# A change to a kernel

A Trainium2 kernel in Tile. Each change is traced through the code before it is run; then its result is given, and at the end why.

## The inputs

The reference program's inputs, by name, type and shape:

~~~text
x: float32 [8, 512, 512]
ctx_1024: float32 [8, 77, 512]
L0_xattn_Wq: float32 [512, 512]
L0_xattn_bq: float32 [512]
L0_xattn_Wk: float32 [512, 512]
L0_xattn_bk: float32 [512]
L0_xattn_Wv: float32 [512, 512]
L0_xattn_bv: float32 [512]
L0_xattn_Wo: float32 [512, 512]
L0_xattn_bo: float32 [512]
L0_ffn_ln1_weight: float32 [512]
L0_ffn_ln1_bias: float32 [512]
L0_ffn_ln2_weight: float32 [512]
L0_ffn_ln2_bias: float32 [512]
L0_ffn_qkv_weight: float32 [768, 512]
L0_ffn_proj_weight: float32 [512, 512]
L0_ffn_router_weight: float32 [512, 8]
L0_ffn_moe_w1: float32 [8, 512, 1024]
L0_ffn_moe_w2: float32 [8, 1024, 512]
~~~

## The kernel

This version passes the check below.

~~~python
from contextlib import ExitStack
import concourse.bass as bass
import concourse.tile as tile
from concourse import mybir
from concourse._compat import with_exitstack
from concourse.masks import make_identity
F32 = mybir.dt.float32
FR = mybir.dt.float32r
I32 = mybir.dt.int32
AF = mybir.ActivationFunctionType
ALU = mybir.AluOpType
AX = mybir.AxisListType
PSUM = bass.MemoryType.PSUM
DRAM = bass.MemoryType.DRAM
P = 128
D = 512
C = D // P
S = 8
L = 512
NB = L // P
NT = S * NB
SK = 77
HPC = 4
HK = HPC * SK
KCH = 103
KOFF = (0, 103, 205)
G = 4
QKV = 768
QH = QKV // 2
LATE = 32
SOON = 2
E = 8
F = 1024
FC = F // P
CAP = 1280
J = CAP // P
EPS = 1e-5
SCALE = 32.0 ** -0.5
NEG = -1.0e30
ZW = D + E
@with_exitstack
def xattn_moe_kernel(
    ctx: ExitStack,
    tc: tile.TileContext,
    x, ctxT, Wq, bq, Wk, bk, Wv, bv, Wo, bo,
    ln1w, ln1b, ln2w, ln2b, qkvT, projT, router, w1, w2, out,
):
    nc = tc.nc
    v, act, gp, pe = nc.vector, nc.scalar, nc.gpsimd, nc.tensor
    const = ctx.enter_context(tc.tile_pool(name="const", bufs=1))
    dram = ctx.enter_context(tc.tile_pool(name="dram", bufs=1, space=DRAM))
    zbuf = dram.tile([S * L, ZW], F32, name="zbuf")
    xbbuf = dram.tile([S * L, D], F32, name="xbbuf")
    obuf = dram.tile([S, P, C, 2, L], F32, name="obuf")
    vbuf = dram.tile([S, SK, 2, D], F32, name="vbuf")
    ident = const.tile([P, P], F32, name="ident")
    make_identity(nc, ident)
    ones_f = const.tile([P, P], F32, name="ones_f")
    gp.memset(ones_f, 1.0)
    ones = const.tile([P, P], FR, name="ones")
    v.tensor_copy(ones, ones_f)
    before_f = const.tile([P, P], F32, name="before_f")
    gp.affine_select(
        out=before_f, in_=ones_f, pattern=[[1, P]], compare_op=ALU.is_gt, fill=0.0,
        base=0, channel_multiplier=-1,
    )
    before = const.tile([P, P], FR, name="before")
    v.tensor_copy(before, before_f)
    mhalf = const.tile([P, 2, NB], F32, name="mhalf")
    gp.memset(mhalf, -0.5)
    vecs = []
    def vec(ap, name):
        t = const.tile([P, C], F32, name=name)
        vecs.append((t, ap))
        return t
    bq_s, bk_s = vec(bq, "bq_s"), vec(bk, "bk_s")
    l1w, l1b = vec(ln1w, "l1w"), vec(ln1b, "l1b")
    l2w, l2b = vec(ln2w, "l2w"), vec(ln2b, "l2b")
    gidx = const.tile([P, E * J], I32, name="gidx")
    sidx = const.tile([P, E * J], I32, name="sidx")
    cnt = const.tile([P, E], I32, name="cnt")
    def passes(out, hi_l, lo_l, hi_r, lo_r, first, last, pin=False):
        ins = pe.matmul(out, hi_l, hi_r, start=first, stop=False)
        if pin:
            tc.keep_in_program_order(ins)
        pe.matmul(out, hi_l, lo_r, start=False, stop=False)
        pe.matmul(out, lo_l, hi_r, start=False, stop=last)
    def split(hi, lo, src, hi_eng, lo_eng):
        (hi_eng.copy if hi_eng is act else hi_eng.tensor_copy)(hi, src)
        lo_eng.tensor_tensor(lo, src, hi, ALU.subtract)
    def minus_mean_r(pool, mv, r):
        t = pool.tile(list(r.shape), F32, name="nmr")
        gp.tensor_tensor(t, mv[:, :, 0:1].rearrange("p t o -> p (t o)"), r, ALU.mult)
        gp.tensor_scalar(t, t, -1.0, None, ALU.mult)
        return t
    def load_weight(raws, hi, lo, w, n, tag="raw"):
        for c in range(C):
            raw = raws.tile([P, QKV], F32, name="raw", tag=tag)
            nc.sync.dma_start(out=raw[:, 0:n], in_=w[c * P : (c + 1) * P, :])
            split(hi[:, c, :], lo[:, c, :], raw[:, 0:n], act, v)
    with ExitStack() as st1:
        px = st1.enter_context(tc.tile_pool(name="a_x", bufs=2))
        pxt = st1.enter_context(tc.tile_pool(name="a_xt", bufs=2))
        pwq = st1.enter_context(tc.tile_pool(name="a_wq", bufs=1))
        pkt = st1.enter_context(tc.tile_pool(name="a_kt", bufs=1))
        pd0 = st1.enter_context(tc.tile_pool(name="a_d0", bufs=1))
        wts = st1.enter_context(tc.tile_pool(name="a_w", bufs=1))
        ps_t = st1.enter_context(tc.tile_pool(name="a_ps_t", bufs=2, space=PSUM))
        wq_h = pwq.tile([P, C, D], FR, name="wq_h")
        wq_l = pwq.tile([P, C, D], FR, name="wq_l")
        identr = wts.tile([P, P], FR, name="identr")
        v.tensor_copy(identr, ident)
        cmask_f = wts.tile([P, HPC, SK], F32, name="cmask_f")
        gp.memset(cmask_f, 0.0)
        gp.affine_select(
            out=cmask_f, in_=cmask_f, pattern=[[0, HPC], [-1, SK]], compare_op=ALU.is_ge,
            fill=NEG, base=0, channel_multiplier=1,
        )
        cmask = wts.tile([P, HK], FR, name="cmask")
        v.tensor_copy(cmask, cmask_f.rearrange("p j k -> p (j k)"))
        bo_s = pkt.tile([P, D], F32, name="bo_s")
        kT = pkt.tile([P, C, S * SK], F32, name="kT")
        kdiag = [
            p.tile([P, 2, C, HPC, SK], FR, name=f"kdiag{i}") for i, p in enumerate((pd0, wts))
        ]
        vdiag = [
            p.tile([KCH, 2, 3, C, P], FR, name=f"vdiag{i}") for i, p in enumerate((pd0, wts))
        ]
        for t in kdiag:
            gp.memset(t.bitcast(F32), 0.0)
        for t in vdiag:
            gp.memset(t.bitcast(F32), 0.0)
        xs, xTs, qs, pTs, scs = {}, {}, {}, {}, {}
        def load_x(s):
            x4 = px.tile([P, NB, D], F32, name="x4")
            nc.sync.dma_start(
                out=x4, in_=x[s * L : (s + 1) * L, :].rearrange("(t p) d -> p t d", p=P)
            )
            xs[s] = [x4]
        def stats_x(s, t):
            if t == 0:
                xs[s].append(px.tile([P, NB, 2], F32, name="mv"))
            st = px.tile([P, 6], F32, name="st")
            v.bn_stats(st, xs[s][0][:, t, :])
            v.bn_aggr(xs[s][1][:, t, :], st)
        def norm_x(s):
            mv = xs[s].pop()
            r = px.tile([P, NB], F32, name="r")
            gp.tensor_scalar(r, mv[:, :, 1:2].rearrange("p t o -> p (t o)"), EPS, None, ALU.add)
            gp.tensor_tensor(r, r, mhalf[:, 0, :], ALU.pow)
            xs[s] += [r, minus_mean_r(px, mv, r)]
            xTs[s] = pxt.tile([P, 2, C, L], FR, name="xT")
        def transpose_x(s, t):
            x4, r, nmr = xs[s]
            xn = px.tile([P, D], F32, name="xn")
            gp.tensor_scalar(
                xn, x4[:, t, :], r[:, t : t + 1], nmr[:, t : t + 1], ALU.mult, ALU.add
            )
            tps = ps_t.tile([P, C, P], F32, name="tp")
            for c in range(C):
                pe.transpose(tps[:, c, :], xn[:, c * P : (c + 1) * P], ident)
            ts = slice(t * P, (t + 1) * P)
            split(xTs[s][:, 0, :, ts], xTs[s][:, 1, :, ts], tps, act, v)
            gp.tensor_tensor(x4[:, t, :], x4[:, t, :], bo_s, ALU.add)
            if t == NB - 1:
                nc.sync.dma_start(
                    out=xbbuf[s * L : (s + 1) * L, :].rearrange("(t p) d -> p t d", p=P), in_=x4
                )
        with ExitStack() as st0:
            kp = st0.enter_context(tc.tile_pool(name="k_w", bufs=1))
            kr = st0.enter_context(tc.tile_pool(name="k_r", bufs=4))
            kv2 = st0.enter_context(tc.tile_pool(name="k_v", bufs=2))
            ps_k = st0.enter_context(tc.tile_pool(name="k_ps", bufs=2, space=PSUM))
            ps_v = st0.enter_context(tc.tile_pool(name="k_psv", bufs=2, space=PSUM))
            wk_h = kp.tile([P, C, D], FR, name="wk_h")
            wk_l = kp.tile([P, C, D], FR, name="wk_l")
            ct_h = kp.tile([P, C, S * SK], FR, name="ct_h")
            ct_l = kp.tile([P, C, S * SK], FR, name="ct_l")
            wv_h = kp.tile([P, C, D], FR, name="wv_h")
            wv_l = kp.tile([P, C, D], FR, name="wv_l")
            def take(hi, lo, src, n, c):
                raw = kr.tile([P, S * SK], F32, name="raw")
                nc.sync.dma_start(out=raw[:, 0:n], in_=src[c * P : (c + 1) * P, :])
                split(hi[:, c, :], lo[:, c, :], raw[:, 0:n], act, v)
            for c in range(C):
                take(ct_h, ct_l, ctxT, S * SK, c)
                take(wk_h, wk_l, Wk, D, c)
            for c in range(C):
                take(wv_h, wv_l, Wv, D, c)
            for t, ap in vecs:
                nc.sync.dma_start(out=t, in_=ap)
            bv_s = kp.tile([P, D], F32, name="bv_s")
            nc.sync.dma_start(out=bv_s, in_=bv.partition_broadcast(P))
            nc.sync.dma_start(out=bo_s, in_=bo.partition_broadcast(P))
            load_x(0)
            for c in range(C):
                take(wq_h, wq_l, Wq, D, c)
            load_x(1)
            for m2 in range(C // 2):
                ms = (2 * m2, 2 * m2 + 1)
                kps = {m: ps_k.tile([P, 2, 512], F32, name="kps") for m in ms}
                for c in range(C):
                    for m in ms:
                        ws = slice(m * P, (m + 1) * P)
                        for h in range(2):
                            cols = slice(h * HK, (h + 1) * HK)
                            passes(
                                kps[m][:, h, 0:HK], wk_h[:, c, ws], wk_l[:, c, ws],
                                ct_h[:, c, cols], ct_l[:, c, cols], c == 0, c == C - 1,
                            )
                for m in ms:
                    act.activation(
                        kT[:, m, :].rearrange("p (h n) -> p h n", h=2), kps[m][:, :, 0:HK],
                        AF.Identity, bias=bk_s[:, m : m + 1],
                    )
            for s in range(S):
                vps = ps_v.tile([SK, D], F32, name="vps")
                ks = slice(s * SK, (s + 1) * SK)
                for c in range(C):
                    passes(
                        vps, ct_h[:, c, ks], ct_l[:, c, ks], wv_h[:, c, :], wv_l[:, c, :],
                        c == 0, c == C - 1,
                    )
                raw = kr.tile([P, S * SK], F32, name="raw")
                vf = raw[:SK, 0:D]
                v.tensor_tensor(vf, vps, bv_s[:SK, :], ALU.add)
                vr = kv2.tile([SK, 2, D], FR, name="vr")
                split(vr[:, 0, :], vr[:, 1, :], vf, act, gp)
                nc.sync.dma_start(out=vbuf[s], in_=vr.bitcast(F32))
        p5, p4, p2, p3 = (
            st1.enter_context(tc.tile_pool(name=f"a_{n}", bufs=n, reuse_waits="tile"))
            for n in (5, 4, 2, 3)
        )
        ps_s = st1.enter_context(tc.tile_pool(name="a_ps_s", bufs=2, space=PSUM, reuse_waits="tile"))
        ps_m = st1.enter_context(tc.tile_pool(name="a_ps_m", bufs=2, space=PSUM, reuse_waits="tile"))
        def keys(s, j):
            kd = kdiag[s % 2]
            rows = slice(32 * j, 32 * j + 32)
            split(
                kd[rows, 0, :, j, :], kd[rows, 1, :, j, :],
                kT[rows, :, s * SK : (s + 1) * SK], act, gp,
            )
        def values(s):
            vd = vdiag[s % 2]
            for i in range(3):
                for j in range(HPC):
                    own = max(KOFF[i], i * KCH)
                    a, b = max(own, j * SK), min(KOFF[i] + KCH, (j + 1) * SK)
                    if a < b:
                        for hl in range(2):
                            nc.sync.dma_start(
                                out=vd[a - KOFF[i] : b - KOFF[i], hl, i, :, 32 * j : 32 * j + 32]
                                .bitcast(F32),
                                in_=vbuf[s, a - j * SK : b - j * SK, hl, :].rearrange(
                                    "k (c d) -> k c d", c=C
                                )[:, :, 32 * j : 32 * j + 32],
                            )
        def queries(s, m):
            qps = ps_m.tile([P, L], F32, name="mm")
            ws = slice(m * P, (m + 1) * P)
            for c in range(C):
                passes(
                    qps, wq_h[:, c, ws], wq_l[:, c, ws], xTs[s][:, 0, c, :], xTs[s][:, 1, c, :],
                    c == 0, c == C - 1,
                )
            q = p5.tile([P, 2, L], FR, name="q")
            act.activation(q[:, 0, :], qps, AF.Identity, bias=bq_s[:, m : m + 1])
            v.scalar_tensor_tensor(
                q[:, 1, :], qps, bq_s[:, m : m + 1], q[:, 0, :], ALU.add, ALU.subtract
            )
            qs[s, m] = q
        def scores(s, c, tp):
            q, kd = qs[s, c], kdiag[s % 2]
            kc = [kd[:, hl, c, :, :].rearrange("p j k -> p (j k)") for hl in range(2)]
            sps = ps_s.tile([P, 2, 512], F32, name="sps")
            for k in range(2):
                t = 2 * tp + k
                ts = slice(t * P, (t + 1) * P)
                if t == 0:
                    pe.matmul(sps[:, k, 0:HK], identr, cmask, start=True, stop=False)
                passes(sps[:, k, 0:HK], q[:, 0, ts], q[:, 1, ts], kc[0], kc[1], t > 0, True)
            sv = sps[:, :, 0:HK].rearrange("p k (j n) -> p k j n", n=SK)
            mx = p3.tile([P, 2, HPC], F32, name="mx")
            v.tensor_reduce(mx, sv, AX.X, ALU.max)
            gp.tensor_scalar(mx, mx, -SCALE, None, ALU.mult)
            sc = p4.tile([P, 2, HPC, SK], F32, name="sc")
            sm = p4.tile([P, 2, HPC], F32, name="sm")
            for k in range(2):
                for j in range(HPC):
                    act.activation(
                        sc[:, k, j, :], sps[:, k, j * SK : (j + 1) * SK], AF.Exp,
                        bias=mx[:, k, j : j + 1], scale=SCALE,
                        accum_out=sm[:, k, j : j + 1] if tp else None,
                    )
            scs[s, c, tp] = sc, sm
        def normalise_p(s, c, tp):
            sc, sm = scs[s, c, tp]
            if tp == 0:
                v.tensor_reduce(sm, sc, AX.X, ALU.add)
            v.reciprocal(sm, sm)
            gp.tensor_tensor(
                sc, sc, sm.unsqueeze(3).to_broadcast([P, 2, HPC, SK]), ALU.mult
            )
        def transpose_p(s, c, tp):
            if tp == 0:
                pTs[s, c] = p2.tile([KCH, 2, 3, L], FR, name="pT")
            pT, sc = pTs[s, c], scs.pop((s, c, tp))[0]
            for k in range(2):
                t = 2 * tp + k
                scf = sc[:, k, :, :].rearrange("p j n -> p (j n)")
                tps = ps_t.tile([P, C, P], F32, name="tp")
                for i in range(3):
                    pe.transpose(tps[:KCH, i, :], scf[:, KOFF[i] : KOFF[i] + KCH], ident)
                ts = slice(t * P, (t + 1) * P)
                split(pT[:, 0, :, ts], pT[:, 1, :, ts], tps[:KCH, 0:3, :], act, v)
        def attend(s, c):
            pT, vd = pTs.pop((s, c)), vdiag[s % 2]
            ops = ps_m.tile([P, L], F32, name="mm")
            for i in range(3):
                passes(
                    ops, vd[:, 0, i, c, :], vd[:, 1, i, c, :], pT[:, 0, i, :], pT[:, 1, i, :],
                    i == 0, i == 2,
                )
            o = p3.tile([P, 2, L], FR, name="o")
            split(o[:, 0, :], o[:, 1, :], ops, act, v)
            nc.sync.dma_start(out=obuf[s, :, c, :, :], in_=o.bitcast(F32))
        def unit(h):
            return h // 8, h // 2 % 4, h % 2
        H = S * C * 2
        for h in range(-14, H + 3):
            if 0 <= h < H:
                scores(*unit(h))
            if 0 <= h - 1 < H:
                normalise_p(*unit(h - 1))
            if 0 <= h - 2 < H:
                transpose_p(*unit(h - 2))
            if 0 <= h - 3 < H and h % 2 == 0:
                attend(*unit(h - 3)[:2])
            for s in range(S):
                d = h - 8 * s
                if d == -14 and s > 1:
                    load_x(s)
                if -12 <= d < -8:
                    stats_x(s, d + 12)
                if d == -9:
                    norm_x(s)
                if -8 <= d < -4:
                    transpose_x(s, d + 8)
                if -6 <= d < -2:
                    keys(s, d + 6)
                if d == -3:
                    values(s)
                if d in (-4, -2, 0, 2):
                    queries(s, d // 2 + 2)
    with ExitStack() as st2:
        def pool(name, bufs, **kw):
            return st2.enter_context(
                tc.tile_pool(name=name, bufs=bufs, reuse_waits="tile", **kw)
            )
        p4 = pool("b_4", 4)
        pwo = pool("b_wo", 1)
        pwqkv = pool("b_wqkv", 1)
        pot = pool("b_ot", 2)
        pz = pool("b_z", 2)
        psm = pool("b_sm", 2)
        pres = pool("b_res", 10)
        pq = pool("b_q", 3)
        pkv = pool("b_kv", 2)
        p3 = pool("b_3", 3)
        wp = pool("b_w", 1)
        p1 = pool("b_1", 1)
        p2 = pool("b_2", 2)
        phid = pool("b_hid", 9)
        ps_t = pool("b_ps_t", 2, space=PSUM)
        ps_m = pool("b_ps_m", 4, space=PSUM)
        ps_r = pool("b_ps_r", 1, space=PSUM)
        ps_i = pool("b_ps_i", 1, space=PSUM)
        wo_h = pwo.tile([P, C, D], FR, name="wo_h")
        wo_l = pwo.tile([P, C, D], FR, name="wo_l")
        load_weight(p4, wo_h, wo_l, Wo, D, "pr")
        def in_columns(b):
            t = pz.tile([P, D], F32, name="z").rearrange("p (c n) -> p c n", c=C)
            v.tensor_copy(t, b.unsqueeze(2).to_broadcast([P, C, P]))
            return t
        bc = in_columns(l1b)
        wqkv_h = pwqkv.tile([P, C, QKV], FR, name="wqkv_h")
        wqkv_l = pwqkv.tile([P, C, QKV], FR, name="wqkv_l")
        bps = [ps_m.tile([P, D], F32, name="mm") for _ in range(2)]
        for c in range(C):
            raw = p4.tile([P, QKV], F32, name="raw", tag="pr")
            nc.sync.dma_start(out=raw, in_=qkvT[c * P : (c + 1) * P, :])
            act.activation(wqkv_h[:, c, :], raw, AF.Copy, scale=l1w[:, c : c + 1])
            v.scalar_tensor_tensor(
                wqkv_l[:, c, :], raw, l1w[:, c : c + 1], wqkv_h[:, c, :], ALU.mult, ALU.subtract
            )
            for h in range(2):
                pe.matmul(
                    bps[h][:, 0:QH], bc[:, c, :], raw[:, h * QH : (h + 1) * QH],
                    start=(c == 0), stop=(c == C - 1),
                )
        qb = pwqkv.tile([64, 2, QH], FR, name="qb")
        gp.memset(qb.bitcast(F32), 0.0)
        for h in range(2):
            hi = p4.tile([P, QH], FR, name="hi", tag="pr")
            v.tensor_copy(hi[0:64, :], bps[h][0:64, 0:QH])
            v.tensor_copy(qb[0:1, h, :], bps[h][0:1, 0:QH])
            v.tensor_tensor(qb[32:33, h, :], bps[h][32:33, 0:QH], hi[32:33, :], ALU.subtract)
        taken = wp.tile([P, E], FR, name="taken")
        gp.memset(taken.bitcast(F32), 0.0)
        idps = ps_i.tile([P, E * J], F32, name="idps")
        wpr_h = wp.tile([P, C, D], FR, name="wpr_h")
        wpr_l = wp.tile([P, C, D], FR, name="wpr_l")
        wrt = wp.tile([P, C, E], F32, name="wrt")
        rb = wp.tile([P, E], F32, name="rb")
        lsb = wp.tile([P, S, NB, E], F32, name="lsb")
        tok1 = wp.tile([P, S, NB], F32, name="tok1")
        first = wp.tile([P, NB, E], F32, name="first")
        ebase = wp.tile([P, NB, E], F32, name="ebase")
        col = wp.tile([P, P], F32, name="col")
        def prepare_later_steps():
            load_weight(p4, wpr_h, wpr_l, projT, D, "pr")
            nc.sync.dma_start(out=wrt, in_=router.rearrange("(c p) d -> p c d", p=P))
            bps = ps_r.tile([P, NB, E], F32, name="lps")
            bc = in_columns(l2b)
            for c in range(C):
                pe.matmul(
                    bps[:, 0, :], bc[:, c, :], wrt[:, c, :], start=(c == 0), stop=(c == C - 1)
                )
            v.tensor_copy(rb, bps[:, 0, :])
            for c in range(C):
                v.tensor_scalar(wrt[:, c, :], wrt[:, c, :], l2w[:, c : c + 1], None, ALU.mult)
            tok_i = wp.tile([P, S, NB], I32, name="tok_i")
            gp.iota(tok_i, pattern=[[L, S], [P, NB]], base=1, channel_multiplier=1)
            v.tensor_copy(tok1, tok_i)
            int8s = wp.tile([P, NB, E], I32, name="int8s")
            gp.iota(int8s, pattern=[[0, NB], [-1, E]], base=E, channel_multiplier=0)
            v.tensor_copy(first, int8s)
            v.tensor_scalar(ebase, first, -float(CAP), float(E * CAP), ALU.mult, ALU.add)
            col_i = wp.tile([P, P], I32, name="col_i")
            gp.iota(col_i, pattern=[[1, P]], base=0, channel_multiplier=0)
            v.tensor_copy(col, col_i)
        def transposed(src):
            tps = ps_t.tile([P, C, P], F32, name="tp")
            for c in range(C):
                ins = pe.transpose(tps[:, c, :], src[:, c * P : (c + 1) * P], ident)
                if c == 0:
                    tc.keep_in_program_order(ins)
            return tps
        HS = S // 2
        tiles = [(s, 0) for s in range(HS)]
        for t in range(NB - 1):
            for s in range(HS):
                tiles += [(HS + s, t), (s, t + 1)]
        tiles += [(HS + s, NB - 1) for s in range(HS)]
        def late(k):
            return LATE <= k
        kvs = {}
        ress, hids, zs, qs, scs, aos, z2s, mvs, rs = ({} for _ in range(9))
        def add_stats(key, k, ps, dst):
            if k % 2 == 0:
                mvs[key, k // 2] = psm.tile([P, 2, 2], F32, name=f"mv{key}")
            mv = mvs[key, k // 2][:, k % 2, :]
            if not late(k):
                v.scalar_tensor_tensor(
                    dst, ps, 1.0, dst, ALU.mult, ALU.add, accum_out=mv[:, 0:1]
                )
            else:
                pe.matmul(ps, ident, dst, start=False, stop=True)
                act.activation(dst, ps, AF.Copy, accum_out=mv[:, 0:1])
            v.tensor_scalar(mv[:, 0:1], mv[:, 0:1], -1.0 / D, None, ALU.mult)
            act.activation(ps, dst, AF.Square, bias=mv[:, 0:1], accum_out=mv[:, 1:2])
        def load(k):
            s, t = tiles[k]
            r0 = s * L + t * P
            res = pres.tile([P, D], F32, name="res")
            nc.sync.dma_start(out=res, in_=xbbuf[r0 : r0 + P, :])
            oT = pot.tile([P, C, 2, P], FR, name="oT")
            nc.sync.dma_start(out=oT.bitcast(F32), in_=obuf[s, :, :, :, t * P : (t + 1) * P])
            ress[k] = res, oT
        def cross_out(k):
            res, oT = ress[k]
            wps = ps_m.tile([P, D], F32, name="mm")
            for c in range(C):
                passes(
                    wps, oT[:, c, 0, :], oT[:, c, 1, :], wo_h[:, c, :], wo_l[:, c, :],
                    c == 0, c == C - 1 and not late(k), c == 0,
                )
            add_stats(1, k, wps, res)
        def norm1(u):
            mv = mvs.pop((1, u))
            var = mv[:, :, 1:2].rearrange("p t o -> p (t o)")
            r = psm.tile([P, 2, 2], F32, name="r")
            gp.tensor_scalar(r[:, 0, :], var, 1.0 / D, EPS, ALU.mult, ALU.add)
            gp.tensor_scalar(r[:, 1, :], var, (1.0 + EPS) / D, EPS * EPS, ALU.mult, ALU.add)
            gp.tensor_tensor(r, r, mhalf[:, :, 0:2], ALU.pow)
            nmr = psm.tile([P, 2, 2], F32, name="nmr1")
            mean = mv[:, :, 0:1].rearrange("p t o -> p o t")
            gp.tensor_tensor(nmr, r, mean.to_broadcast([P, 2, 2]), ALU.mult)
            rs[1, u] = r, nmr
        def norm_z(k):
            r, nmr = rs[1, k // 2]
            u = k % 2
            hid = phid.tile([P, D], F32, name="hid")
            z = pz.tile([P, D], F32, name="z")
            for i, dst in ((1, z), (0, hid)):
                act.activation(
                    dst, ress[k][0], AF.Identity, bias=nmr[:, i, u : u + 1],
                    scale=r[:, i, u : u + 1],
                )
            hids[k] = hid
            zs[k] = z
        def turn_z(k):
            hl = pz.tile([P, 2, C, P], FR, name="zThl")
            split(hl[:, 0], hl[:, 1], transposed(zs.pop(k)), act, v)
            zs[k] = hl
        def queries(k):
            s, t = tiles[k]
            hl = zs.pop(k)
            if s == 0:
                kvs[t] = pkv.tile([P, S, G, 64], F32, name="kv")
            q = pq.tile([P, G, 32, HPC], F32, name="q")
            for h in range(2):
                qps = ps_m.tile([P, D], F32, name="mm")
                cols = slice(h * QH, (h + 1) * QH)
                ins = pe.matmul(qps[:, 0:QH], ones[0:64, :], qb[:, h, :], start=True, stop=False)
                tc.keep_in_program_order(ins)
                for c in range(C):
                    passes(
                        qps[:, 0:QH], hl[:, 0, c, :], hl[:, 1, c, :],
                        wqkv_h[:, c, cols], wqkv_l[:, c, cols], False, c == C - 1,
                    )
                qv = qps[:, 0:QH].rearrange("p (g x) -> p g x", g=2)
                gs = slice(2 * h, 2 * h + 2)
                act.copy(
                    q[:, gs].rearrange("p g d j -> p g j d"),
                    qv[:, :, 0:128].rearrange("p g (j d) -> p g j d", d=32),
                )
                act.copy(kvs[t][:, s, gs, :], qv[:, :, 128:192])
            qs[k] = q
        def scores(k):
            s, t = tiles[k]
            n = s + 1
            q = qs.pop(k)
            sc = p3.tile([P, G, S, HPC], F32, name="sc")
            for g in range(G):
                pr = p4.tile([P, S, 32, HPC], F32, name="pr")
                gp.tensor_tensor(
                    pr[:, 0:n],
                    q[:, g].unsqueeze(1).to_broadcast([P, n, 32, HPC]),
                    kvs[t][:, 0:n, g, 0:32].unsqueeze(3).to_broadcast([P, n, 32, HPC]),
                    ALU.mult,
                )
                v.tensor_reduce(
                    sc[:, g, 0:n, :], pr[:, 0:n].rearrange("p n d j -> p n j d"), AX.X, ALU.add
                )
            scv = sc[:, :, 0:n, :]
            by_key = scv.rearrange("p g n j -> p g j n")
            mx = p2.tile([P, G, HPC], F32, name="mx")
            v.tensor_reduce(mx, by_key, AX.X, ALU.max)
            v.tensor_tensor(scv, scv, mx.unsqueeze(2).to_broadcast([P, G, n, HPC]), ALU.subtract)
            act.activation(scv, scv, AF.Exp, scale=SCALE)
            sm = p2.tile([P, G, HPC], F32, name="sm")
            v.tensor_reduce(sm, by_key, AX.X, ALU.add)
            v.reciprocal(sm, sm)
            v.tensor_tensor(scv, scv, sm.unsqueeze(2).to_broadcast([P, G, n, HPC]), ALU.mult)
            scs[k] = sc
        def attend(k):
            s, t = tiles[k]
            n = s + 1
            sc = scs.pop(k)
            ao = p2.tile([P, G, HPC, 32], F32, name="ao")
            for g in range(G):
                pr = p4.tile([P, S, HPC, 32], F32, name="pr")
                (v if g == 3 and n > 5 else gp).tensor_tensor(
                    pr[:, 0:n],
                    kvs[t][:, 0:n, g, 32:64].unsqueeze(2).to_broadcast([P, n, HPC, 32]),
                    sc[:, g, 0:n, :].unsqueeze(3).to_broadcast([P, n, HPC, 32]),
                    ALU.mult,
                )
                v.tensor_reduce(
                    ao[:, g], pr[:, 0:n].rearrange("p n j d -> p j d n"), AX.X, ALU.add
                )
            aos[k] = ao
        def turn_ao(k):
            ao = aos.pop(k)
            tps = ps_t.tile([P, C, P], F32, name="tp")
            for g in range(G):
                ins = pe.transpose(tps[:, g, :], ao[:, g].rearrange("p j d -> p (j d)"), ident)
                if g == 0:
                    tc.keep_in_program_order(ins)
            aT = p2.tile([P, 2, C, P], FR, name="aT")
            split(aT[:, 0], aT[:, 1], tps, act, v)
            aos[k] = aT
        def self_out(k):
            aT, hid, res = aos.pop(k), hids[k], ress.pop(k)[0]
            hps = ps_m.tile([P, D], F32, name="mm")
            for c in range(C):
                passes(
                    hps, aT[:, 0, c, :], aT[:, 1, c, :], wpr_h[:, c, :], wpr_l[:, c, :],
                    c == 0, c == C - 1 and not late(k), c == 0,
                )
            add_stats(2, k, hps, hid)
            gp.tensor_tensor(res, res, hid, ALU.add)
            s, t = tiles[k]
            r0 = s * L + t * P
            nc.sync.dma_start(out=out[r0 : r0 + P, :], in_=res)
        def norm2(u):
            mv = mvs.pop((2, u))
            r = psm.tile([P, 2], F32, name="r2")
            gp.tensor_scalar(
                r, mv[:, :, 1:2].rearrange("p t o -> p (t o)"), 1.0 / D, EPS, ALU.mult, ALU.add
            )
            gp.tensor_tensor(r, r, mhalf[:, 0, 0:2], ALU.pow)
            nmr = psm.tile([P, 2], F32, name="nmr2")
            gp.tensor_tensor(nmr, r, mv[:, :, 0:1].rearrange("p t o -> p (t o)"), ALU.mult)
            rs[2, u] = r, nmr
        def norm_z2(k):
            s, t = tiles[k]
            r, nmr = rs[2, k // 2]
            u = k % 2
            z = p2.tile([P, D], F32, name="z2")
            act.activation(
                z, hids.pop(k), AF.Identity, bias=nmr[:, u : u + 1], scale=r[:, u : u + 1]
            )
            r0 = s * L + t * P
            nc.sync.dma_start(out=zbuf[r0 : r0 + P, 0:D], in_=z)
            z2s[k] = z
        def turn_z2(k):
            zT = p2.tile([P, C, P], F32, name="zT")
            act.copy(zT, transposed(z2s.pop(k)))
            z2s[k] = zT
        def logits(k):
            s, t = tiles[k]
            zT = z2s.pop(k)
            lps = ps_r.tile([P, E], F32, name="lps")
            for c in range(C):
                ins = pe.matmul(
                    lps, zT[:, c, :], wrt[:, c, :], start=(c == 0), stop=(c == C - 1)
                )
                if c == 0:
                    tc.keep_in_program_order(ins)
            v.tensor_tensor(lsb[:, s, t, :], lps, rb, ALU.add)
        routed = {}
        def small(name, *shape):
            return p2.tile([P, NB, *shape], F32, name=name)
        def over_e(a):
            return a.unsqueeze(2).to_broadcast([P, NB, E])
        def route(s):
            lps = lsb[:, s]
            lg = small("lg", E)
            lmax = small("lmax")
            v.tensor_reduce(lmax, lps, AX.X, ALU.max)
            v.tensor_tensor(lg, lps, over_e(lmax), ALU.subtract)
            v.tensor_scalar(lg, lg, -104.0, None, ALU.max)
            cand, cmax = small("cand", E), small("cmax")
            oh = p2.tile([P, 2, NB, E], F32, name="oh")
            v.scalar_tensor_tensor(cand, lg, 0.0, first, ALU.is_equal, ALU.mult)
            v.tensor_reduce(cmax, cand, AX.X, ALU.max)
            v.tensor_tensor(oh[:, 0], cand, over_e(cmax), ALU.is_equal)
            v.scalar_tensor_tensor(lg, oh[:, 0], -1.0e6, lg, ALU.mult, ALU.add)
            m2 = small("m2")
            v.tensor_reduce(m2, lg, AX.X, ALU.max)
            v.tensor_tensor(cand, lg, over_e(m2), ALU.is_equal)
            v.tensor_tensor(cand, cand, first, ALU.mult)
            v.tensor_reduce(cmax, cand, AX.X, ALU.max)
            v.tensor_tensor(oh[:, 1], cand, over_e(cmax), ALU.is_equal)
            took = p2.tile([P, NB, E], FR, name="took")
            prev = p2.tile([P, NB, E], FR, name="prev")
            v.tensor_tensor(took, oh[:, 0], oh[:, 1], ALU.add)
            v.tensor_copy(prev[:, 0, :], taken)
            for t in range(1, NB):
                v.tensor_tensor(prev[:, t, :], prev[:, t - 1, :], took[:, t - 1, :], ALU.add)
            v.tensor_tensor(taken, prev[:, NB - 1, :], took[:, NB - 1, :], ALU.add)
            routed[s] = oh, m2, took, prev
        def places(s):
            oh, m2, took, prev = routed[s]
            mm = ps_m.tile([P, D], F32, name="mm")
            rflat = mm[:, 0 : NB * E]
            rps = rflat.rearrange("p (t e) -> p t e", e=E)
            pe.matmul(rflat, before, took.rearrange("p t e -> p (t e)"), start=True, stop=False)
            pe.matmul(rflat, ones, prev.rearrange("p t e -> p (t e)"), start=False, stop=True)
            full, place = small("full", E), small("place", E)
            v.tensor_scalar(full, rps, float(CAP), float(4 * E * CAP), ALU.is_ge, ALU.mult)
            v.tensor_tensor(place, rps, ebase, ALU.add)
            v.tensor_tensor(place, place, full, ALU.add)
            tmp = p2.tile([P, 2, NB, E], F32, name="tmp")
            v.tensor_tensor(tmp, oh, place.unsqueeze(1).to_broadcast([P, 2, NB, E]), ALU.mult)
            pl = p2.tile([P, 2, NB], F32, name="pl")
            v.tensor_reduce(pl, tmp, AX.X, ALU.add)
            pl_i = p2.tile([P, 2, NB], I32, name="pl_i")
            v.tensor_copy(pl_i, pl)
            at_i = p2.tile([P, 2, 2, NB], I32, name="at_i")
            v.tensor_scalar(at_i[:, 0], pl_i, P - 1, None, ALU.bitwise_and)
            v.tensor_scalar(at_i[:, 1], pl_i, 7, None, ALU.logical_shift_right)
            at = p2.tile([P, 2, 2, NB], F32, name="at")
            v.tensor_copy(at, at_i)
            e2, pk = small("e2"), p2.tile([P, 2, NB], F32, name="pk")
            act.activation(e2, m2, AF.Exp)
            den = small("den")
            v.tensor_scalar(den, e2, 1.0, None, ALU.add)
            v.reciprocal(pk[:, 0, :], den)
            v.tensor_tensor(pk[:, 1, :], e2, pk[:, 0, :], ALU.mult)
            weighted = p2.tile([P, 2, NB, E], F32, name="weighted")
            v.tensor_tensor(
                weighted, oh, pk.unsqueeze(3).to_broadcast([P, 2, NB, E]), ALU.mult
            )
            wexp = small("wexp", E)
            v.tensor_tensor(wexp, weighted[:, 0], weighted[:, 1], ALU.add)
            nc.sync.dma_start(
                out=zbuf[s * L : (s + 1) * L, D:ZW].rearrange("(t p) e -> p t e", p=P), in_=wexp
            )
            routed[s] = at
        def slots(s, k):
            at = routed[s]
            to_row = p2.tile([P, NB, P], FR, name="to_row")
            for t in range(NB):
                v.tensor_scalar(
                    to_row[:, t, :], col, at[:, 0, k, t : t + 1], tok1[:, s, t : t + 1],
                    ALU.is_equal, ALU.mult,
                )
            to_tile = p2.tile([P, NB, E * J], FR, name="to_tile")
            v.tensor_tensor(
                to_tile, at[:, 1, k, :].unsqueeze(2).to_broadcast([P, NB, E * J]),
                col[:, 0 : E * J].unsqueeze(1).to_broadcast([P, NB, E * J]), ALU.is_equal,
            )
            for t in range(NB):
                pe.matmul(
                    idps, to_row[:, t, :], to_tile[:, t, :],
                    start=(s == 0 and k == 0 and t == 0),
                    stop=(s == S - 1 and k == 1 and t == NB - 1),
                )
        for i in range(-6, NT + 11):
            def at_lag(f, lag):
                if 0 <= i + lag < NT:
                    f(i + lag)
            def at_pair(f, lag):
                if 0 <= i + lag < NT and (i + lag) % 2 == 1:
                    f((i + lag) // 2)
            def at_batch(f, lag):
                if 0 <= i + lag < NT and tiles[i + lag][1] == NB - 1:
                    f(tiles[i + lag][0])
            def at_z2(f, lag):
                for k in range(NT):
                    if k + lag - (SOON if k >= NT - 4 else 0) == i:
                        f(k)
            at_lag(load, 6)
            if i == -2:
                prepare_later_steps()
            at_lag(turn_ao, -2)
            at_lag(turn_z, 1)
            at_lag(cross_out, 5)
            at_z2(turn_z2, 6)
            at_lag(queries, 1)
            at_lag(scores, 0)
            at_lag(self_out, -2)
            at_batch(route, -7)
            at_z2(logits, 6)
            at_batch(places, -8)
            at_batch(lambda s: slots(s, 0), -9)
            at_batch(lambda s: slots(s, 1), -10)
            at_lag(attend, -1)
            at_pair(norm1, 5)
            at_pair(norm2, -2)
            at_lag(norm_z, 2)
            at_z2(norm_z2, 5)
        cps = ps_r.tile([P, E], F32, name="lps")
        pe.matmul(cps, ones, taken, start=True, stop=True)
        v.tensor_copy(cnt, cps)
        ids = p1.tile([P, E * J], F32, name="ids")
        none = p1.tile([P, E * J], F32, name="none")
        v.tensor_scalar(ids, idps, -1.0, None, ALU.add)
        v.tensor_scalar(none, ids, 0.0, float(2 * S * L), ALU.is_lt, ALU.mult)
        v.tensor_tensor(none, none, ids, ALU.add)
        v.tensor_copy(sidx, none)
        v.tensor_scalar(ids, ids, 0.0, None, ALU.max)
        v.tensor_copy(gidx, ids)
    with ExitStack() as st3:
        def pool(name, bufs, **kw):
            return st3.enter_context(
                tc.tile_pool(name=name, bufs=bufs, reuse_waits="tile", **kw)
            )
        p1 = pool("c_1", 1)
        raws = pool("c_r", 3)
        wsets = [[pool(f"c_w{i}{n}", 1) for n in range(4)] for i in range(2)]
        px = pool("c_x", 1)
        p2 = pool("c_2", 2)
        p4 = pool("c_4", 4)
        ps_t = pool("c_ps_t", 2, space=PSUM)
        ps_h = pool("c_ps_h", 2, space=PSUM)
        ps_y = pool("c_ps_y", 4, space=PSUM)
        NP = 2 * P
        counts = [
            nc.values_load(
                cnt[0:1, e : e + 1], min_val=0, max_val=S * L,
                skip_runtime_bounds_check_because="a count of tokens",
            )
            for e in range(E)
        ]
        zg = [p1.tile([P, 2, ZW], F32, name=f"zg{i}") for i in range(3)]
        xe = [px.tile([P, 2, C, NP], FR, name=f"xe{i}") for i in range(3)]
        def place_of(e, g):
            return 2 if g % 2 else (e + g // 2) % 2 if g == 0 else e % 2
        def gather(e, g):
            for i in range(2):
                c0 = e * J + 2 * g + i
                gp.indirect_dma_start(
                    out=zg[place_of(e, g)][:, i, :], out_offset=None, in_=zbuf[:, :],
                    in_offset=bass.IndirectOffsetOnAxis(ap=gidx[:, c0 : c0 + 1], axis=0),
                )
        def prepare(e, g):
            src, dst = zg[place_of(e, g)], xe[place_of(e, g)]
            f = p1.tile([P, C, NP], F32, name="xf")
            for c2 in range(2):
                tps = ps_t.tile([P, 2, NP], F32, name="tp")
                for k in range(2):
                    c = 2 * c2 + k
                    for i in range(2):
                        ins = pe.transpose(
                            tps[:, k, i * P : (i + 1) * P], src[:, i, c * P : (c + 1) * P], ident
                        )
                        if c + i == 0:
                            tc.keep_in_program_order(ins)
                    act.activation(
                        f[:, c, :], tps[:, k, :], AF.Identity,
                        bias=l2b[:, c : c + 1], scale=l2w[:, c : c + 1],
                    )
                cs = slice(2 * c2, 2 * c2 + 2)
                split(dst[:, 0, cs, :], dst[:, 1, cs, :], f[:, cs, :], v, gp)
        def load_weights(e):
            wpool = wsets[e % 2]
            w1h = wpool[0].tile([P, FC, C, P], FR, name="w1h")
            w1l = wpool[1].tile([P, FC, C, P], FR, name="w1l")
            w2h = wpool[2].tile([P, FC, D], FR, name="w2h")
            w2l = wpool[3].tile([P, FC, D], FR, name="w2l")
            w1v = w1[e].rearrange("(c p) f -> p c f", p=P)
            def kept(ins):
                if e > 0:
                    tc.keep_in_program_order(ins)
            def steps():
                for f in range(FC):
                    raw = raws.tile([P, C, P], F32, name="raw")
                    nc.sync.dma_start(out=raw, in_=w1v[:, :, f * P : (f + 1) * P])
                    kept(act.copy(w1h[:, f], raw))
                    v.tensor_tensor(w1l[:, f], raw, w1h[:, f], ALU.subtract)
                    yield
                for f in range(FC):
                    raw = raws.tile([P, D], F32, name="raw")
                    nc.sync.dma_start(out=raw, in_=w2[e, f * P : (f + 1) * P, :])
                    kept(act.copy(w2h[:, f], raw))
                    (v if e > 0 else gp).tensor_tensor(w2l[:, f], raw, w2h[:, f], ALU.subtract)
                    yield
            return (w1h, w1l, w2h, w2l), steps()
        def pair(e, g, ws, ahead, steps=()):
            steps = iter(steps)
            w1h, w1l, w2h, w2l = ws
            z, xs = zg[place_of(e, g)], xe[place_of(e, g)]
            rg = p2.tile([P, 2, D], F32, name="rg")
            for i in range(2):
                c0 = e * J + 2 * g + i
                gp.indirect_dma_start(
                    out=rg[:, i, :], out_offset=None, in_=out[:, :],
                    in_offset=bass.IndirectOffsetOnAxis(ap=gidx[:, c0 : c0 + 1], axis=0),
                )
            hs = []
            for f2 in range(FC // 2):
                hps = ps_h.tile([P, 2, NP], F32, name="hps")
                for k in range(2):
                    f = 2 * f2 + k
                    for c in range(C):
                        passes(
                            hps[:, k, :], w1h[:, f, c, :], w1l[:, f, c, :],
                            xs[:, 0, c, :], xs[:, 1, c, :], c == 0, c == C - 1,
                        )
                hf = p2.tile([P, 2, NP], F32, name="hf")
                tc.keep_in_program_order(act.activation(hf, hps, AF.Gelu_apprx_tanh))
                h = p4.tile([P, 2, 2, NP], FR, name="h")
                split(h[:, 0], h[:, 1], hf, v, v)
                hs.append(h)
                next(steps, None)
            for eg in ahead:
                prepare(*eg)
            for _ in range(FC // 2):
                next(steps, None)
            ys = [ps_y.tile([P, D], F32, name="yps") for _ in range(2)]
            for i in range(2):
                cs = slice(i * P, (i + 1) * P)
                for f in range(FC):
                    h, k = hs[f // 2], f % 2
                    passes(
                        ys[i], h[:, 0, k, cs], h[:, 1, k, cs], w2h[:, f, :], w2l[:, f, :],
                        f == 0, f == FC - 1,
                    )
            for i in range(2):
                c0 = e * J + 2 * g + i
                v.scalar_tensor_tensor(
                    rg[:, i, :], ys[i], z[:, i, D + e : D + e + 1], rg[:, i, :],
                    ALU.mult, ALU.add,
                )
                gp.indirect_dma_start(
                    out=out[:, :],
                    out_offset=bass.IndirectOffsetOnAxis(ap=sidx[:, c0 : c0 + 1], axis=0),
                    in_=rg[:, i, :], in_offset=None,
                    bounds_check=S * L - 1, oob_is_err=False,
                )
        def single(e, g, ws):
            w1h, w1l, w2h, w2l = ws
            z, xs = zg[place_of(e, g)], xe[place_of(e, g)]
            c0 = e * J + 2 * g
            rg = p2.tile([P, 2, D], F32, name="rg")
            gp.indirect_dma_start(
                out=rg[:, 0, :], out_offset=None, in_=out[:, :],
                in_offset=bass.IndirectOffsetOnAxis(ap=gidx[:, c0 : c0 + 1], axis=0),
            )
            hps = [ps_y.tile([P, D], F32, name="yps") for _ in range(2)]
            hfs = [p2.tile([P, C, P], F32, name="hf") for _ in range(2)]
            hs = [p4.tile([P, 2, C, P], FR, name="h") for _ in range(2)]
            ys = ps_y.tile([P, D], F32, name="yps")
            def fc1(k, cs):
                for c in cs:
                    fs = slice(C * k, C * k + C)
                    passes(
                        hps[k], xs[:, 0, c, 0:P], xs[:, 1, c, 0:P],
                        w1h[:, fs, c, :], w1l[:, fs, c, :], c == 0, c == C - 1, True,
                    )
            def turn(k):
                tps = ps_t.tile([P, C, P], F32, name="tp")
                for c in range(C):
                    ins = pe.transpose(tps[:, c, :], hfs[k][:, c, :], ident)
                    if c == 0:
                        tc.keep_in_program_order(ins)
                split(hs[k][:, 0], hs[k][:, 1], tps, act, v)
            def fc2(k, cs):
                for c in cs:
                    f = C * k + c
                    passes(
                        ys, hs[k][:, 0, c, :], hs[k][:, 1, c, :], w2h[:, f, :], w2l[:, f, :],
                        f == 0, f == FC - 1, True,
                    )
            fc1(0, range(C))
            act.activation(hfs[0].rearrange("p c n -> p (c n)"), hps[0], AF.Gelu_apprx_tanh)
            fc1(1, range(2))
            turn(0)
            fc1(1, range(2, C))
            act.activation(hfs[1].rearrange("p c n -> p (c n)"), hps[1], AF.Gelu_apprx_tanh)
            fc2(0, range(3))
            turn(1)
            fc2(0, range(3, C))
            fc2(1, range(C))
            v.scalar_tensor_tensor(
                rg[:, 0, :], ys, z[:, 0, D + e : D + e + 1], rg[:, 0, :], ALU.mult, ALU.add
            )
            gp.indirect_dma_start(
                out=out[:, :],
                out_offset=bass.IndirectOffsetOnAxis(ap=sidx[:, c0 : c0 + 1], axis=0),
                in_=rg[:, 0, :], in_offset=None,
                bounds_check=S * L - 1, oob_is_err=False,
            )
        ws, steps = load_weights(0)
        for _ in steps:
            pass
        gather(0, 0)
        prepare(0, 0)
        for e in range(E):
            gather(e, 1)
            nxt, steps = load_weights(e + 1) if e + 1 < E else (None, ())
            pair(e, 0, ws, [(e, 1)], steps)
            gather(e, 2)
            if e + 1 < E:
                gather(e + 1, 0)
            pair(e, 1, ws, [(e, 2)] + ([(e + 1, 0)] if e + 1 < E else []), steps)
            for g in range(2, J // 2):
                with tc.If(counts[e] > g * NP + P) as full:
                    more = g + 1 < J // 2
                    if more:
                        gather(e, g + 1)
                    pair(e, g, ws, [(e, g + 1)] if more else [])
                with full.Else():
                    with tc.If(counts[e] > g * NP):
                        single(e, g, ws)
            ws = nxt
def kernel(**inputs):
    import numpy as _np
    import concourse.bacc as _bacc
    from concourse.bass_utils import run_bass_kernel_spmd as _run
    a = {n: _np.asarray(t) for n, t in inputs.items()}
    def chunks(t):
        return t.reshape(C, P).T
    X, N = "L0_xattn_", "L0_ffn_"
    given = [
        ("x", a["x"].reshape(S * L, D)),
        ("ctxT", a["ctx_1024"].reshape(S * SK, D).T),
        ("Wq", a[X + "Wq"]), ("bq", chunks(a[X + "bq"])),
        ("Wk", a[X + "Wk"]), ("bk", chunks(a[X + "bk"])),
        ("Wv", a[X + "Wv"]), ("bv", a[X + "bv"]),
        ("Wo", a[X + "Wo"]), ("bo", a[X + "bo"]),
        ("ln1w", chunks(a[N + "ln1_weight"])), ("ln1b", chunks(a[N + "ln1_bias"])),
        ("ln2w", chunks(a[N + "ln2_weight"])), ("ln2b", chunks(a[N + "ln2_bias"])),
        ("qkvT", a[N + "qkv_weight"].T), ("projT", a[N + "proj_weight"].T),
        ("router", a[N + "router_weight"]),
        ("w1", a[N + "moe_w1"]), ("w2", a[N + "moe_w2"]),
    ]
    nc = _bacc.Bacc("TRN2", target_bir_lowering=False, num_devices=1)
    arrays, args = {}, []
    for name, t in given:
        t = _np.ascontiguousarray(t)
        arrays[f"in_{name}_dram"] = t
        args.append(
            nc.dram_tensor(f"in_{name}_dram", t.shape, F32, kind="ExternalInput").ap()
        )
    args.append(nc.dram_tensor("out_dram", (S * L, D), F32, kind="ExternalOutput").ap())
    with tile.TileContext(nc, schedule_with_timeline_sim=True) as tc:
        xattn_moe_kernel(tc, *args)
    r = _run(nc, [arrays], core_ids=[0])
    return r.results[0]["out_dram"].reshape(S, L, D)
~~~

## The check

Each version is built for the chip and then run in the instruction-level simulator with its race detector on. The run must end, and the outputs must be finite and agree with the reference within bounds. A version can fail by a data race, a semaphore race, a deadlock, NaN or inf, wrong values, a read of memory that it has not written, or a refusal by the build. The simulator fills memory that was never written with NaN and refuses most reads of bytes that still belong to an earlier tile. Tile gives a tile its slot at its first write; tiles of one tag take their slots in the order in which the code first writes them, while other ready work may be reordered; a deadlock over slots is found when the kernel is built.

## Change 1, to the kernel above

~~~diff
--- before.py
+++ after.py
@@ -27,8 +27,7 @@
 G = 4
 QKV = 768
 QH = QKV // 2
-LATE = 32
-SOON = 2
+LAGS = dict(ao=2, z=-1, cross=-5, z2=4, q=-1, sc=0, so=2, route=4, log=4, pl=5, s0=6, s1=6, at=1, n1=-5, n2=2, nz=-2, nz2=3, load=-6, soon=0)
 E = 8
 F = 1024
 FC = F // P
@@ -452,21 +451,13 @@
             for s in range(HS):
                 tiles += [(HS + s, t), (s, t + 1)]
         tiles += [(HS + s, NB - 1) for s in range(HS)]
-        def late(k):
-            return LATE <= k
         kvs = {}
         ress, hids, zs, qs, scs, aos, z2s, mvs, rs = ({} for _ in range(9))
         def add_stats(key, k, ps, dst):
             if k % 2 == 0:
                 mvs[key, k // 2] = psm.tile([P, 2, 2], F32, name=f"mv{key}")
             mv = mvs[key, k // 2][:, k % 2, :]
-            if not late(k):
-                v.scalar_tensor_tensor(
-                    dst, ps, 1.0, dst, ALU.mult, ALU.add, accum_out=mv[:, 0:1]
-                )
-            else:
-                pe.matmul(ps, ident, dst, start=False, stop=True)
-                act.activation(dst, ps, AF.Copy, accum_out=mv[:, 0:1])
+            v.scalar_tensor_tensor(dst, ps, 1.0, dst, ALU.mult, ALU.add, accum_out=mv[:, 0:1])
             v.tensor_scalar(mv[:, 0:1], mv[:, 0:1], -1.0 / D, None, ALU.mult)
             act.activation(ps, dst, AF.Square, bias=mv[:, 0:1], accum_out=mv[:, 1:2])
         def load(k):
@@ -483,7 +474,7 @@
             for c in range(C):
                 passes(
                     wps, oT[:, c, 0, :], oT[:, c, 1, :], wo_h[:, c, :], wo_l[:, c, :],
-                    c == 0, c == C - 1 and not late(k), c == 0,
+                    c == 0, c == C - 1, c == 0,
                 )
             add_stats(1, k, wps, res)
         def norm1(u):
@@ -597,7 +588,7 @@
             for c in range(C):
                 passes(
                     hps, aT[:, 0, c, :], aT[:, 1, c, :], wpr_h[:, c, :], wpr_l[:, c, :],
-                    c == 0, c == C - 1 and not late(k), c == 0,
+                    c == 0, c == C - 1, c == 0,
                 )
             add_stats(2, k, hps, hid)
             gp.tensor_tensor(res, res, hid, ALU.add)
@@ -739,30 +730,31 @@
             def at_batch(f, lag):
                 if 0 <= i + lag < NT and tiles[i + lag][1] == NB - 1:
                     f(tiles[i + lag][0])
+            g = LAGS
             def at_z2(f, lag):
                 for k in range(NT):
-                    if k + lag - (SOON if k >= NT - 4 else 0) == i:
+                    if k + lag - (g["soon"] if k >= NT - 4 else 0) == i:
                         f(k)
-            at_lag(load, 6)
+            at_lag(load, -g["load"])
             if i == -2:
                 prepare_later_steps()
-            at_lag(turn_ao, -2)
-            at_lag(turn_z, 1)
-            at_lag(cross_out, 5)
-            at_z2(turn_z2, 6)
-            at_lag(queries, 1)
-            at_lag(scores, 0)
-            at_lag(self_out, -2)
-            at_batch(route, -7)
-            at_z2(logits, 6)
-            at_batch(places, -8)
-            at_batch(lambda s: slots(s, 0), -9)
-            at_batch(lambda s: slots(s, 1), -10)
-            at_lag(attend, -1)
-            at_pair(norm1, 5)
-            at_pair(norm2, -2)
-            at_lag(norm_z, 2)
-            at_z2(norm_z2, 5)
+            at_lag(turn_ao, -g["ao"])
+            at_lag(turn_z, -g["z"])
+            at_lag(cross_out, -g["cross"])
+            at_z2(turn_z2, g["z2"])
+            at_lag(queries, -g["q"])
+            at_lag(scores, -g["sc"])
+            at_lag(self_out, -g["so"])
+            at_batch(route, -g["route"])
+            at_z2(logits, g["log"])
+            at_batch(places, -g["pl"])
+            at_batch(lambda s: slots(s, 0), -g["s0"])
+            at_batch(lambda s: slots(s, 1), -g["s1"])
+            at_lag(attend, -g["at"])
+            at_pair(norm1, -g["n1"])
+            at_pair(norm2, -g["n2"])
+            at_lag(norm_z, -g["nz"])
+            at_z2(norm_z2, g["nz2"])
         cps = ps_r.tile([P, E], F32, name="lps")
         pe.matmul(cps, ones, taken, start=True, stop=True)
         v.tensor_copy(cnt, cps)
~~~

### Trace

**Step 1. The hunks, in order.**
1. `LATE` and `SOON` go, and a dict `LAGS` arrives. No buffer is touched.
2. `late` is removed. `add_stats` always takes the `v.scalar_tensor_tensor` path with `dst` (SBUF), `ps` (PSUM tag `mm`) and `mv`. The `pe.matmul(ps, ident, dst, ...)` and the `AF.Copy` activation go.
3. `cross_out`: the `stop` flag of the last pass becomes `c == C - 1`.
4. `self_out`: the same for `hps`.
5. The stage loop takes its lags from `g = LAGS`. New values against old: turn_z2 6→4, logits 6→4, norm_z2 5→3, route 7→4, places 8→5, slots(0) 9→6, slots(1) 10→6, SOON 2→0. The others keep their values. Tags touched include `z2`, `zT`, `lps`, `lsb`, `oh`, `m2`, `took`, `prev`, `at`, `to_row`, `to_tile`, `idps`.

**Step 2. Names.** Is any removed name still read? `late` was used in `add_stats`, `cross_out` and `self_out`, and all three are edited. `SOON` becomes `g["soon"]`. `g` is a local of the kernel function. `scores`, `attend` and `turn_ao` bind their own `g` in `for g in range(G)`, and stage 3 rebinds it only after the stage loop has ended. Every key read (`ao, z, cross, z2, q, sc, so, route, log, pl, s0, s1, at, n1, n2, nz, nz2, load, soon`) exists in the dict. Closed.

**Step 3. The single statistics path.** `v.scalar_tensor_tensor(dst, ps, 1.0, dst, ...)` takes one PSUM input and one SBUF input. The PSUM page allows VectorE at most one tensor input from PSUM, so the operands are legal. The group now ends with `stop` at c=3 in the third pass, so no group is left waiting for the removed identity matmul. `ps` is then overwritten by the Square activation in fp32 from `dst`, as it already was for k < 32. No wait hangs on the removed matmul. Closed.

**Step 4. Signs of the unchanged lags.** `at_lag(load, -g["load"])` gives +6, `cross` +5, `n1` +5, `nz` +2, `z` and `q` +1, `sc` 0, `at` -1, `ao` -2, `so` -2, `n2` -2. Each equals its former value, so the chain from load to self_out is traced in the same places as before.

**Step 5. Is norm_z2 too early?** For a pair u, `norm2(u)` runs when i - 2 = 2u + 1, so i = 2u + 3. `norm_z2(2u)` runs at i = 2u + 3 and `norm_z2(2u+1)` at 2u + 4. In trip i = 2u + 3 the line `at_pair(norm2, -g["n2"])` comes before `at_z2(norm_z2, g["nz2"])`, so `rs[2, u]` exists. `hids[k]` was completed by `self_out(k)` at k + 2. With u = 0: self_out(0) at 2, self_out(1) at 3, norm2(0) at 3, norm_z2(0) at 3. The tightest case holds on trace order.

**Step 6. turn_z2 and logits.** `turn_z2(k)` runs at i = k + 4 and reads `z2s[k]` written at k + 3. `logits(k)` runs at the same i = k + 4, later in the body, and pops the `zT` that turn_z2 just stored. Tag `z2` has two slots: norm_z2(k+1) at k + 4 follows turn_z2(k), so at most one older tile is live. No cycle over slots. `wrt` and `rb` come from `prepare_later_steps` at i = -2, well before logits(0) at i = 4.

**Step 7. route against logits.** Does every tile's logits get into `lsb` before `route(s)` reads it? `at_batch(route, -4)` fires when tile k = i - 4 has t = 3. The tile list: k = 0..3 are (0..3, 0). Then k = 4..11 are (4,0),(0,1),(5,0),(1,1),(6,0),(2,1),(7,0),(3,1). Then k = 12..19 run the same with t = 1 and 2. Then k = 20..27 are (4,2),(0,3),(5,2),(1,3),(6,2),(2,3),(7,2),(3,3), and k = 28..31 are (4..7, 3). Batch 0 therefore ends at k = 21.
- `route(0)` is traced at i = 25.
- `logits(21)`, which writes `lsb[:, 0, 3, :]`, is traced when k + 4 = i, so also at i = 25.
- Within the body, the order is `at_batch(route, -g["route"])`, then `at_z2(logits, g["log"])`, then places.

So in trip 25 route is traced first. Its `lps = lsb[:, s]` covers [P, NB, E] with all four t, and `v.tensor_reduce(lmax, lps, AX.X, ALU.max)` reads the t = 3 row. Only the rows from k = 1, 5 + 8·0 (tile (0,1)) and 13 (tile (0,2)) are in place.

**Step 8. Correction of those indices, and other writers.** Batch 0's tiles are k = 0, 5, 13 and 21, with logits at i = 4, 9, 17 and 25. The first three are before route and the fourth is after. Does anything else write `lsb[:, 0, 3, :]`? The tile comes from `wp.tile([P, S, NB, E], F32, name="lsb")` with no memset, and the only writer is `v.tensor_tensor(lsb[:, s, t, :], lps, rb, ALU.add)`. None does.

Could reordering rescue it? Dependencies are taken from trace order, so the later write must wait for the earlier read (write after read). The scheduler cannot move logits(21) ahead. Before the change, route(0) came at 28 and logits(21) at 27, so the row was in place.

**Step 9. The middle and last trips.** `route(1)` at i = 27 against logits(23) at 27: the same order. `route(7)` at i = 35 against logits(31) at 35: the same, since `soon` is 0. All eight batches read their last row unwritten, on every schedule.

**Step 10. Form of the failure.** The 32 bytes per partition at `lsb[:, 0, 3, :]` lie in the `b_w` pool, opened after stage 1's pools closed, so they are either never written (NaN) or still hold a stage 1 tile's data. Which of the two is not computed here, yet stage 1 fills much of the same range with weights. Either case is a read of unwritten or foreign bytes. NaN further on would be its consequence.

**Step 11. Remaining places.** `places(s)` at k + 5 follows route at k + 4. In the dense tail, route(4..7) are at 32..35 and places(4) at 33, before route(6) at 34 needs the first `oh` slot of the two. `slots(s,0)` and `slots(s,1)` are both at k + 6, after places. places(6) at 35 needs the `at` slot freed by slots(4) at 34. `to_row` is written twice per trip and each is consumed within its own call. The `idps` start condition is still met first, by s = 0, k = 0, t = 0. The last trip needed is i = 37, below NT + 11 = 43. No deadlock appears.

**Step 12. Weighing.** One fault is certain: route reads the t = 3 row of `lsb` one statement group before its only writer is traced. It is met at trip 25, before any output depends on it. A report as NaN is the nearest alternative. The forecast is a read of bytes that this tile never had written.

Verdict before the run: it reads memory that it has not written, or goes out of bounds (chance of passing: 3 in 100).

### Result

The version read memory that it had not written, or went out of bounds.

~~~text
RuntimeError: Attempt to read data for sbuf tensor lsb_4531 (id: 484) accessed memory that's potentially conflicting with
  - q_3691 (line 265, id: 402)
~~~

## Trying a fix

Steps 7 to 9 found this fault. `lsb_4531` is the `lsb` whose t = 3 row `route` reads ahead of `logits`; `q_3691` (line 265) is likely the stage 1 `q`, whose bytes that row still holds. The repair must trace each `route` after its last `logits`: `route=5` suffices for all batches.

~~~diff
--- before.py
+++ after.py
@@ -28,5 +28,5 @@
 QKV = 768
 QH = QKV // 2
-LAGS = dict(ao=2, z=-1, cross=-5, z2=4, q=-1, sc=0, so=2, route=4, log=4, pl=5, s0=6, s1=6, at=1, n1=-5, n2=2, nz=-2, nz2=3, load=-6, soon=0)
+LAGS = dict(ao=2, z=-1, cross=-5, z2=4, q=-1, sc=0, so=2, route=5, log=4, pl=5, s0=6, s1=6, at=1, n1=-5, n2=2, nz=-2, nz2=3, load=-6, soon=0)
 E = 8
 F = 1024
~~~

`route(0)` moves to trip 26, after `logits(21)` at 25, and `route(7)` to 36, after `logits(31)` at 35. `places(s)` shares the trip of `route(s)` but stands later in the body, and slots follow one trip on. Each `oh` is consumed in its own trip, so its two slots suffice. The remaining risk is a slot deadlock or another fault of the shorter lags that the early read hid; none is visible in the code. Chance of passing: 91 in 100.

The patched version passed the check.

The pass confirms that one more trip for `route` puts all eight batches' last rows in `lsb` before they are read, and that no slot deadlock follows; the patched version was not run on a chip. It cures the fault. It gives up one trip of the shortened `route` lag (5 in place of 4, against 7 before). Placing the `at_batch(route, ...)` line below the `logits` line would be another place to mend.

## Why change 1 failed

Tile takes dependencies from the traced order, so a read traced above its only writer gets no wait on it. The check refuses such a read of bytes that still belong to an earlier tile. Before the change, lags of 7 for `route` and at most 6 for `logits` (4 for the last four tiles, through `SOON`) kept `route` at least one trip behind, whatever the order in the body. By the code, a chip would be harmed too: each batch's last tile would be routed from leftover bytes (not run).

The trace in hindsight. Steps 7 and 8 decided it: both calls fall in trip 25, with `route` traced first and no other writer of `lsb`.

Step 7 is false in "Only the rows from k = 1": k = 1 is tile (1, 0), and batch 0's first row comes from k = 0. Step 8 corrects this to k = 0, 5, 13 and 21, with logits at 4, 9, 17 and 25.

Step 10 left open whether the bytes were never written or another tile's. The message settles it for the read that stopped the run: they conflict with another tile. The patched version keeps every lag of the change but that of `route`, and its pass supports steps 2 to 6, where no fault was found. Step 11's trips for `places` and `slots` stand, while `route` now shares its trip with `places`. No step guessed at left-out lines.

To carry over. When stage lags of a software-pipelined loop are shortened, find for each whole-batch reader the trip in which its last row is written. It must not be later than the reader's trip, and if it is the reader's own trip, the writer's line must stand above the reader's in the body.
